# A change to a kernel

A Trainium2 kernel in raw Bass. Each change is traced through the code before it is run; then its result is given, and at the end why.

## The inputs

From the reference program:

~~~python
kernel_name = 'mk_adaln_attn_ffn_d1_seqx_r8_65ba74'
~~~

The reference program's inputs, by name, type and shape:

~~~text
x: float32 [4, 256, 256]
fside_BxSxS_0: float32 [4, 256, 256]
cond_512: float32 [4, 64]
L0_cond_w: float32 [256]
L0_cond_u: float32 [256]
L0_attn_Wq: float32 [256, 2048]
L0_attn_Wk: float32 [256, 512]
L0_attn_Wv: float32 [256, 512]
L0_attn_Wg: float32 [2048, 4]
L0_attn_Wd: float32 [512, 4]
L0_attn_Wo: float32 [2048, 256]
L0_cond2_w: float32 [256]
L0_cond2_u: float32 [256]
L0_ffn_gate_weight: float32 [64, 256]
L0_ffn_gate_up_weights: float32 [64, 256, 192]
L0_ffn_down_weights: float32 [64, 96, 256]
~~~

## The kernel

This version passes the check below. Parts that the changes do not touch are left out, as marked.

~~~python
from contextlib import ExitStack
import numpy as np
import concourse.bass as bass
from concourse import mybir
ALU = mybir.AluOpType
ACT = mybir.ActivationFunctionType
AX = mybir.AxisListType
F32 = mybir.dt.float32
F32R = mybir.dt.float32r
U32 = mybir.dt.uint32
I32 = mybir.dt.int32
SP_ENGINE = mybir.EngineType.SP
# ... lines 13 to 24 left out
def adaln_attn_ffn(nc, x_t, side_t, cond, wu_t, wq_l, wk_l, wv_l, wq_t, wv_t, wgd_l, wo_l, gw_t, experts, out):
    _, NB, CC, T = side_t.shape
    C = CC * P
    NT = NB * T
    NTB = NT // P
    TB = T // P
    HD = P
    H = wq_l.shape[2] // HD
    KV = wk_l.shape[2] // HD
    G = H // KV
# ... lines 35 to 37 left out
    I = I2 // 2
    TD = cond.shape[1]
    TOPK = 8
    SCALE = float(HD) ** -0.5
    NU = NB * KV
# ... lines 43 to 45 left out
    R = P // 2
# ... lines 47 to 60 left out
    with ExitStack() as ctx:
# ... lines 62 to 68 left out
        ps = ctx.enter_context(nc.psum_tensor("ps", [P, 8, BANK], F32))
# ... lines 70 to 99 left out
        gd = tiny("gd", [P, TB, 2 * KV])
        ge = tiny("ge", [P, TB, KV])
        gs = tiny("gs", [P, TB, KV])
        gb = tiny("gb", [P, TB, KV])
        bneg = tiny("bneg", [P, KV, TB])
# ... lines 105 to 129 left out
        euk = at("euk", [P, CC, T], take(2 * KIB))
        eukv = at("eukv", [P, CC, T], take(2 * KIB))
        nf = at("nf", [P, CC, T], take(2 * KIB))
        df = at("df", [P, CC, T], take(2 * KIB))
# ... lines 134 to 154 left out
        vf = [at(f"vf{i}", [P, TB, KV * HD], v_off[i]) for i in range(2)]
# ... lines 156 to 164 left out
        lg0 = [at(f"lg0_{i}", [P, G, P], r3 + 6 * KIB * i) for i in range(2)]
        lg1 = [at(f"lg1_{i}", [P, G, T], r3 + 6 * KIB * i + 2 * KIB) for i in range(2)]
# ... lines 167 to 176 left out
        rl, rrep, picked, rcomb, key = (at(n, [P, TB, NE], h0 + 2 * KIB + 512 * i)
# ... lines 178 to 181 left out
        before = at("before", [P, 3, NE], row_off)
        e_base = at("e_base", [P, NE], row_off + 768)
        pair_slot = at("pair_slot", [P, NTB, TOPK], row_off + 1024, U32)
        rtop = at("rtop", [P, TB, TOPK], row_off + 1280)
        rmx = at("rmx", [P, TB], row_off + 1344)
        rs8 = at("rs8", [P, TB], row_off + 1376)
        ri8 = at("ri8", [P, TB], row_off + 1408)
# ... lines 189 to 215 left out
        pairs = [at(f"pairs{r}", [P, NTB, C], w_off + 8 * KIB * r) for r in range(TOPK)]
# ... lines 217 to 229 left out
        dve_seq = sem("dve_seq")
# ... lines 231 to 233 left out
        cond_uv = sem("cond_uv")
        cond_scan = sem("cond_scan")
        cond_sum = sem("cond_sum")
# ... lines 237 to 268 left out
        pe_folded, y_copied = sem("pe_folded"), sem("y_copied")
        summed, y_ready, stored = sem("summed"), sem("y_ready"), sem("stored")
        def round_projs(u):
            b, n = divmod(u, KV)
            r = [("Q", u + 2, i) for i in range(2)] if u + 2 < NU else []
# ... lines 274 to 279 left out
        for j in first_projs + [j for u in range(NU) for j in round_projs(u)]:
            order[j] = len(order)
        jobs = [(0, 0), (0, 1), (0, 2), (1, 0), (0, 3), (1, 1), (1, 2), (1, 3)]
        job_no = {j: i for i, j in enumerate(jobs)}
        PARTS = 5
        round_jobs = [(c, b, part) for c, b in jobs[2:] for part in range(PARTS)]
# ... lines 286 to 291 left out
        QUICK = NB - 2
        quick_block = lambda t: t // TB == QUICK
        def routed_quick(u, step):
            return [b for b in routed(u, step) if b == QUICK]
        def routed_slow(u, step):
            return [b for b in routed(u, step) if b != QUICK]
        def sent_in(u):
            return [t for t, r in enumerate(block_round) if r == u]
# ... lines 300 to 309 left out
        pair_ld = [[wts_ld[2 * r + h] for h in range(2)] for r in range(TOPK)]
        wts_landing = 16 * (PER // 2)
        pair_landing = wts_landing + 16
# ... lines 313 to 333 left out
        HB = NTB // 2
        @block.sync
        def _(sp):
# ... lines 337 to 384 left out
            sp.wait_ge(scores, 3 * NU)
# ... lines 386 to 388 left out
            sp.wait_ge(out_done, NB + TB)
# ... lines 390 to 394 left out
            for d in range(NDBL):
# ... lines 396 to 403 left out
                if j < FIXED:
                    load_rows(d, [slice((2 * j + h) * CAP, (2 * j + h) * CAP + R) for h in range(2)])
                else:
# ... lines 407 to 409 left out
                    if m % AHEAD == 0:
                        _, r16 = nc.values_load_multi_w_load_instructions(
                            t_rows[0:1, 2 * m:2 * (m + AHEAD)], engines=[SP_ENGINE], min_val=0, max_val=NE * CAP - R,
                            skip_runtime_bounds_check_because="each is 0 or an expert's base plus at most its row count less one tile")
# ... lines 414 to 417 left out
            for r in range(TOPK):
# ... lines 419 to 423 left out
                for h in range(2):
                    sp.dma_start(pairs[r][:, h * HB:(h + 1) * HB],
                                 pair_d[k * NT:(k + 1) * NT].rearrange("(p b) c -> p b c", p=P)[:, h * HB:(h + 1) * HB]
                                 ).then_inc(pair_ld[r][h], 16)
            out_t = out.rearrange("b (j p) c -> p (b j) c", p=P)
            sp.wait_ge(y_ready, 1)
            sp.dma_start(out_t[:, 0:HB], x2tm[:, 0:HB]).then_inc(stored, 16)
            for i in range(2):
                sp.wait_ge(y_copied, i + 1)
                sp.dma_start(out_t[:, HB + 2 * i:HB + 2 * i + 2], pairs[0][:, HB + 2 * i:HB + 2 * i + 2]).then_inc(stored, 16)
            sp.wait_ge(stored, 48)
        @block.gpsimd
        def _(pool):
# ... lines 437 to 444 left out
            def cond_products(job):
# ... lines 446 to 448 left out
                nc.gpsimd.tensor_tensor(eukv[:], euk[:], vT[:, :, b * T:(b + 1) * T], ALU.mult).then_inc(cond_uv, 1)
            def cond_sums(job):
                n = job_no[job]
                pool.wait_ge(cond_scan, n + 1)
                pool.wait_ge(cond_uv, n + 1)
                nc.gpsimd.tensor_tensor(df[:], df[:], euk[:], ALU.add).then_inc(cond_sum, 1)
                nc.gpsimd.tensor_tensor(nf[:], nf[:], eukv[:], ALU.add).then_inc(cond_sum, 1)
# ... lines 456 to 468 left out
            def number_last_rows(t):
                r = rows[row_buf(t)]
                if t == LAST[1]:
                    pool.wait_ge(pt_done, 3 * NU)
# ... lines 473 to 485 left out
            def wq_low(n):
                pool.wait_ge(wq_hi, n + 1)
                w = slice(n * G * HD, (n + 1) * G * HD)
                nc.gpsimd.tensor_tensor(wql[:, :, w], wq_raw[:, :, w], f32(wqh[:, :, w]), ALU.subtract).then_inc(wq_lo, 1)
            pool.wait_ge(cond_scan, 1)
            cond_products((0, 0))
            pool.wait_ge(cond_uv, 1)
            nc.gpsimd.tensor_tensor(nf[:], nf[:], eukv[:], ALU.add).then_inc(cond_sum, 2)
# ... lines 494 to 499 left out
            cond_sums((0, 1))
            wq_low(3)
            nc.gpsimd.memset(zero[:], 0.0).then_inc(zeroed, 1)
            for u in range(NU):
                b, n = divmod(u, KV)
                for slot in round_parts(u):
                    for c, jb, part in slot:
                        if part == 0:
                            cond_products((c, jb))
                        if part == 2:
                            for t in sent_in(u):
# ... lines 511 to 517 stand in the diff
                    pool.wait_ge(x_added, 1)
                    nc.gpsimd.memset(tri[:], 0.0).then_inc(tri_zero, 1)
                    pool.wait_ge(tri_zero, 1)
                    nc.gpsimd.affine_select(out=tri[:], in_=tri[:], compare_op=ALU.is_ge, fill=1.0, base=0,
                                            pattern=[[-1, P]], channel_multiplier=1)
                    nc.gpsimd.memset(ones[:], 1.0)
                    nc.gpsimd.memset(before[:, 0, :], 0.0)
                    nc.gpsimd.iota(i_off[:], pattern=[[R, NMORE]], base=R, channel_multiplier=0, allow_small_or_imprecise_dtypes=True)
                    nc.gpsimd.iota(ei_row[:], pattern=[[CAP, NE], [R, NMORE]], base=0, channel_multiplier=0,
                                   allow_small_or_imprecise_dtypes=True)
                    nc.gpsimd.iota(ei_off[:], pattern=[[EW, NE], [0, NMORE]], base=0, channel_multiplier=0,
# ... lines 529 to 535 left out
                for t in sent_in(u):
                    if t == TB * QUICK:
# ... lines 538 to 561 left out
        def _(act):
            seq = [0]
            def link(ins):
                seq[0] += 1
                ins.then_inc(act_seq, 1)
                act.wait_ge(act_seq, seq[0])
            copy = lambda o_, i_, s=1.0: nc.scalar.activation(o_, i_, ACT.Copy, scale=s)
            def proj_hi_part(j):
# ... lines 570 to 573 left out
                if kind == "Q":
                    p3 = p.rearrange("p (m t) -> p m t", m=2)
                    copy(qh[:, 2 * h:2 * h + 2, :], p3[:, :, P:T], -SCALE)
                    copy(qf[:, 2 * h:2 * h + 2, :], p3[:, :, 0:P], -SCALE).then_inc(proj_hi, 1)
                elif kind == "K":
# ... lines 579 to 581 left out
                    copy(kf[:, 2 * h:2 * h + 2, :], p3[:, :, 0:P])
                    copy(kh[:, 2 * h:2 * h + 2, :], p3).then_inc(proj_hi, 1)
                elif kind == "V":
                    if h == 0:
                        copy(vf[i % 2][:, h, 0:BANK // 2], p[:, 0:BANK // 2]).then_inc(proj_hi, 1)
                    else:
                        copy(vf[i % 2][:, h, :], p)
                        copy(vh1[i % 2][:], p).then_inc(proj_hi, 1)
                elif kind == "G":
                    copy(gd[:], p[:, 0:TB * 2 * KV].rearrange("p (t e) -> p t e", t=TB)).then_inc(proj_hi, 1)
                    act.wait_ge(proj_lo, k + 1)
                    nc.scalar.activation(gs[:], ge[:], ACT.Exp).then_inc(gate_exp, 1)
                else:
                    if i > 0:
                        act.wait_ge(rows_stored, 32 * i)
                    copy(brow[:], p[0:8, 0:P]).then_inc(proj_hi, 1)
            def cond_exps(job):
                act.wait_ge(cond_in, job_no[job] + 1)
                nc.scalar.activation(ek[:], ek[:], ACT.Exp)
                nc.scalar.activation(euk[:], euk[:], ACT.Exp).then_inc(cond_exp, 1)
# ... lines 602 to 610 stand in the diff
                    ins.then_inc(norms, 1)
            def softmax_exp(u):
                for i in range(3):
                    act.wait_ge(logits, 3 * u + i + 1)
                    heads = range(G) if i == 0 else range(2 * (i - 1), 2 * i)
                    for h in heads:
                        t = (lg0 if i == 0 else lg1)[u % 2][:, h, :]
                        c = h if i == 0 else G + h
                        ins = nc.scalar.activation(t, t, ACT.Exp, bias=mneg[:, u % 2, c:c + 1], scale=-1.0,
                                                   accum_out=rsum[:, u % 2, c:c + 1])
                    ins.then_inc(exps, 1)
            def load_table(func, i):
                nc.scalar.activation(scrap[:, i:i + 1], tf[:, 0:1], func)
            def route_sig(b):
                act.wait_ge(x_added, b + 1)
                act.wait_ge(cond_uv, job_no[(1, b)] + 1)
                act.wait_ge(cond_scan, job_no[(1, b)] + 1)
                s_ = slice(b * T, (b + 1) * T)
                nc.scalar.activation(vT[:, :, s_], xT[:, :, s_], ACT.Sigmoid).then_inc(sig2_ready, 1)
            def sig_block(i):
                act.wait_ge(x_added, NB + i)
                act.wait_ge(cond_uv, job_no[(1, NB - 1)] + 1)
                act.wait_ge(cond_scan, job_no[(1, NB - 1)] + 1)
                s_ = slice(LAST[i] * P, (LAST[i] + 1) * P)
                nc.scalar.activation(vT[:, :, s_], xT[:, :, s_], ACT.Sigmoid).then_inc(sig2_ready, 1)
            def route_exp(b):
                act.wait_ge(rt_shift, b + (TB if b == NB - 1 else 1))
                nc.scalar.activation(rl[:], rl[:], ACT.Exp).then_inc(rt_exp, 1)
            def fill_rows(t):
                act.wait_ge(pad_set, 2)
                act.wait_ge(h2_turned, t + 1)
                if t == LAST[1]:
                    act.wait_ge(pt_done, 3 * NU)
                elif sent_ahead(t):
                    act.wait_ge(sent[t % 2], sent_ahead(t))
                copy(rows[row_buf(t)][:, :, 0:C], ps[:, turn_bank(t), 0:C].unsqueeze(1).to_broadcast([P, TOPK, C])).then_inc(rows_x, 1)
# ... lines 647 to 652 left out
            cond_exps((0, 0))
            act.wait_ge(ld_x, 16)
            for b in range(NB):
                s_ = slice(b * T, (b + 1) * T)
                nc.scalar.activation(sig[:, :, s_], xT[:, :, s_], ACT.Sigmoid).then_inc(sig_ready, 1)
            def wq_high(n):
                act.wait_ge(ld_wq, 16)
                w = slice(n * G * HD, (n + 1) * G * HD)
                copy(wqh[:, :, w], wq_raw[:, :, w]).then_inc(wq_hi, 1)
            act.wait_ge(gate_mix, 1)
            copy(gmix[:], ps[0:KV, 7, :].rearrange("p (s c) -> p s c", s=2)).then_inc(gmix_out, 1)
            act.wait_ge(gmix_turned, 1)
            copy(wgd[:].rearrange("p c (s n) -> p s c n", s=2),
# ... lines 666 to 673 left out
            cond_exps((0, 1))
            for j in first_projs[4:8]:
                proj_hi_part(j)
            softmax_exp(0)
            for j in first_projs[8:]:
                proj_hi_part(j)
            normalise(0)
            act.wait_ge(wq_lo, KV - 1)
            for u in range(NU):
                n = u % KV
                early, late = round_parts(u)
# ... lines 685 to 690 stand in the diff
                    proj_hi_part(j)
                if u == 0:
                    softmax_exp(1)
                for b in routed_quick(u, 1):
                    route_exp(b)
                for c, jb, part in early:
                    if part == 0:
                        cond_exps((c, jb))
                    if part == 4 and c == 0:
                        h_hi_part(jb)
                for b in routed(u, 0):
                    route_sig(b)
                for t in sent_in(u):
# ... lines 704 to 710 stand in the diff
                for j in projs[nq:] if n == 2 else []:
# ... lines 712 to 730 stand in the diff
            load_table(ACT.Sigmoid, 0)
            for i in range(TB):
                sig_block(i)
            load_table(ACT.Exp, 1)
            route_exp(NB - 1)
            for t in LAST:
                fill_rows(t)
            load_table(ACT.Silu, 2)
            def copy_turned(a):
                n = len(GROUPS[a])
                act.wait_ge(at_done, a + 1)
                if a >= 2:
                    act.wait_ge(dn_done, a - 1)
                copy(aT[a % 2][0:I, 0:n, :], ps[0:I, 4 + a % 2, 0:n * P].rearrange("p (k t) -> p k t", k=n)).then_inc(at_copied, 1)
# ... lines 745 to 751 left out
            def copy_out(a):
# ... lines 753 to 758 left out
                if n == 1:
                    copy(out_rows(d), ps[:, 6 + a % 2, 0:C]).then_inc(out_copied, 1)
                else:
                    copy(eout[:, d % NOUT:d % NOUT + n, :], ps[:, 6 + a % 2, 0:n * C].rearrange("p (k c) -> p k c", k=n)
# ... lines 763 to 768 left out
            def copy_down(g):
                for d in GROUPS[g]:
# ... lines 771 to 779 left out
                    if m % AHEAD == 0:
                        _, o8 = nc.values_load_multi_w_load_instructions(
                            t_off[0:1, 1, m:m + AHEAD], engines=[ACT_ENGINE], min_val=0, max_val=(NE - 1) * EW,
                            skip_runtime_bounds_check_because="each is 0 or an expert's number times the width of its weights")
# ... lines 784 to 787 left out
                    copy(copy_dn[m % NCOPY][0:I], wts[0:I, bass.ds(dn_off[m] + CC * I2, C)]).then_inc(dn_copied, 1)
            for k in range(NTB // 2):
                act.wait_ge(x2_turned, k + 1)
                copy(x2tm[:, 2 * k:2 * k + 2, :], ps[:, 6 + k % 2, :].rearrange("p (t c) -> p t c", t=2)).then_inc(x2_copied, 1)
# ... lines 792 to 796 left out
            for g in range(NR + 2):
# ... lines 798 to 805 left out
                if g == LATE_FROM:
                    act.wait_ge(rows_ld[LATE_BEHIND], 32)
                if LATE_FROM <= g < LATE_FROM + len(LATE_TWOS):
                    for i in range(next_two, next_two + LATE_TWOS[g - LATE_FROM]):
                        load_two(i)
                    next_two += LATE_TWOS[g - LATE_FROM]
                for a in outs:
                    copy_turned(a)
                for u in us:
                    silu(u)
                for a in outs:
# ... lines 817 to 825 stand in the diff
            def link(ins):
                seq[0] += 1
                ins.then_inc(dve_seq, 1)
                dve.wait_ge(dve_seq, seq[0])
            V = nc.vector
            f32 = lambda a: a.bitcast(F32)
            def cond_part(c, b, part):
                n = job_no[(c, b)]
                v = vT[:, :, b * T:(b + 1) * T]
                d = lambda cc: decay[:, c, cc, b:b + 1]
                if part == 0:
                    dve.wait_ge(ld_side[b], 16)
                    V.tensor_scalar(ek[:], v, EXP_CAP, None, ALU.min)
                    for cc in range(CC):
                        ucol = wu[:, 4 * c + 2 + cc:4 * c + 3 + cc]
                        ins = V.tensor_scalar(euk[:, cc, :], v[:, cc, :], ucol, EXP_CAP, ALU.add, ALU.min)
                    ins.then_inc(cond_in, 1)
                elif part == 1:
                    dve.wait_ge(cond_exp, n + 1)
                    link(V.tensor_tensor(ekv[:], ek[:], v, ALU.mult))
                    for cc in range(CC):
                        dd = d(cc).to_broadcast([P, T])
                        V.tensor_tensor_scan(out=nf[:, cc, :], data0=dd, data1=ekv[:, cc, :], initial=0.0, op0=ALU.mult, op1=ALU.add)
                        ins = V.tensor_tensor_scan(out=df[:, cc, :], data0=dd, data1=ek[:, cc, :], initial=0.0, op0=ALU.mult, op1=ALU.add)
                    link(ins)
                elif part == 2:
                    for cc in range(CC):
# ... lines 853 to 863 stand in the diff
                        V.tensor_tensor(hf[:, b % 2], nf[:], sig[:, :, b * T:(b + 1) * T], ALU.mult).then_inc(h_full, 1)
                    else:
                        link(V.scalar_tensor_tensor(out=sig[:, :, b * T:(b + 1) * T], in0=nf[:], scalar=ofac[:, b:b + 1], in1=df[:], op0=ALU.mult, op1=ALU.mult))
            def rev(a):
                return a[:, ::-1]
            def scan_back(c, b, cc):
                dd = decay[:, c, cc, b:b + 1].to_broadcast([P, T])
# ... lines 871 to 877 stand in the diff
                    ins = V.scalar_tensor_tensor(out=df[:, cc, :], in0=db_[:, cc, 1:T + 1], scalar=dd, in1=df[:, cc, :], op0=ALU.mult, op1=ALU.add)
                ins.then_inc(cond_scan, 1)
            def h_lo_part(b):
                dve.wait_ge(h_hi, b + 1)
                V.tensor_tensor(hl[:, b % 2], hf[:, b % 2], f32(hh[:, b % 2]), ALU.subtract).then_inc(h_lo, 1)
            def proj_lo_part(j):
                kind, i, h = j
                k = order[j]
                dve.wait_ge(proj_hi, k + 1)
                p = ps[:, k % 2, :]
                if kind == "Q":
                    s_ = slice(2 * h, 2 * h + 2)
                    V.scalar_tensor_tensor(out=ql[:, s_, :], in0=p.rearrange("p (m t) -> p m t", m=2)[:, :, P:T], scalar=-SCALE,
                                           in1=f32(qh[:, s_, :]), op0=ALU.mult, op1=ALU.subtract).then_inc(proj_lo, 1)
                elif kind == "K":
                    s_ = slice(2 * h, 2 * h + 2)
                    V.tensor_tensor(kl[:, s_, :], p.rearrange("p (m t) -> p m t", m=2), f32(kh[:, s_, :]),
                                    ALU.subtract).then_inc(proj_lo, 1)
                elif kind == "V":
# ... lines 897 to 900 left out
                elif kind == "G":
                    V.tensor_scalar(ge[:], gd[:, :, 0:KV], -1.0, SIG_CAP, ALU.mult, ALU.min).then_inc(proj_lo, 1)
                    dve.wait_ge(gate_exp, i + 1)
                    link(V.tensor_scalar(gs[:], gs[:], 1.0, None, ALU.add))
# ... lines 905 to 909 left out
                    V.scalar_tensor_tensor(out=bneg[:].rearrange("p n t -> p t n"), in0=gb[:], scalar=BIG, in1=gs[:],
                                           op0=ALU.add, op1=ALU.subtract).then_inc(bias_ready, 1)
# ... lines 912 to 918 left out
            def make_logits(u):
                b, n = divmod(u, KV)
                dve.wait_ge(bm_ready, 2 * (b + 1))
                for i in range(3):
                    dve.wait_ge(scores, 3 * u + i + 1)
                    heads = range(G) if i == 0 else range(2 * (i - 1), 2 * i)
                    for h in heads:
                        if i == 0:
                            s, t, m, c = ps[:, 2, h * P:(h + 1) * P], lg0[u % 2][:, h, :], bm0[b % 2][:, n, :], h
                        else:
                            s, t, m, c = ps[:, 2 + i, (h % 2) * T:(h % 2 + 1) * T], lg1[u % 2][:, h, :], bm1[b % 2][:, n, :], G + h
                        ins = V.tensor_tensor_reduce(t, s, m, 1.0, FLT_BIG, ALU.add, ALU.min, mneg[:, u % 2, c:c + 1])
                    ins.then_inc(logits, 1)
            def row_sums(u):
                dve.wait_ge(exps, 3 * u + 3)
                link(V.scalar_tensor_tensor(out=rsum[:, u % 2, 0:G], in0=mneg[:, u % 2, 0:G], scalar=float(T - P) / BIG,
                                            in1=rsum[:, u % 2, 0:G], op0=ALU.mult, op1=ALU.add))
                V.reciprocal(rinv[:, u % 2, :], rsum[:, u % 2, :]).then_inc(recips, 1)
            wide = lambda a: a.unsqueeze(2).to_broadcast([P, TB, NE])
            route_ps = ps[:, 2, 0:TB * NE].rearrange("p (t e) -> p t e", t=TB)
            def route_h(b):
                dve.wait_ge(sig2_ready, b + 1)
                s_ = slice(b * T, (b + 1) * T)
# ... lines 942 to 946 left out
            def route_pick(b):
                dve.wait_ge(consts_ready, 1)
                dve.wait_ge(rt_exp, b + 1)
                for t in range(TB):
                    ins = V.max(rtop[:, t, :], rl[:, t, :])
                link(ins)
                for t in range(TB):
# ... lines 954 to 956 left out
                for t in range(TB):
                    n = TB * b + t
                    V.tensor_tensor(before[:, (n + 1) % 3, :], before[:, n % 3, :], picked[:, t, :], ALU.add).then_inc(rt_pick, 1)
                    dve.wait_ge(rt_pick, n + 1)
                link(V.tensor_tensor(rrep[:], rl[:], picked[:], ALU.mult))
                link(V.tensor_reduce(rs8[:], rrep[:], AX.X, ALU.add))
                link(V.reciprocal(ri8[:], rs8[:]))
                link(V.tensor_tensor(rcomb[:], rrep[:], wide(ri8[:]), ALU.mult))
            def route_key(b):
                dve.wait_ge(pos_done, b + 1)
                V.scalar_tensor_tensor(out=key[:], in0=route_ps, scalar=1.0, in1=e_base[:].unsqueeze(1).to_broadcast([P, TB, NE]),
                                       op0=ALU.add, op1=ALU.add).then_inc(key_made, 1)
                dve.wait_ge(key_made, b + 1)
                link(V.tensor_tensor(key[:], key[:], picked[:], ALU.mult))
            def route_slots(b):
                for t in range(TB):
                    ins = V.max(ktop[:, TB * b + t, :], key[:, t, :])
                link(ins)
                hs = slice(TB * b, TB * (b + 1))
                link(V.tensor_scalar(pair_slot[:, hs], ktop[:, hs], -1.0, None, ALU.add))
            def route_rows(n):
                t = n % TB
# ... lines 979 to 989 left out
            V.tensor_reduce(tfsum[:], cond_b[:].rearrange("p (b d) -> p b d", b=NB), AX.X, ALU.add).then_inc(tf_sum, 1)
            dve.wait_ge(ld_wu, 16)
            cond_part(0, 0, 0)
            dve.wait_ge(tf_ready, 1)
            dve.wait_ge(dec_ready, 1)
            link(V.tensor_scalar(dfac[:], tf[:], 0.5, 0.5, ALU.mult, ALU.add))
            V.tensor_scalar(ofac[:], tf[:], 0.2, 0.8, ALU.mult, ALU.add)
# ... lines 997 to 1000 left out
            cond_part(0, 0, 1)
            scan_back(0, 0, 0)
            link(scan_back(0, 0, 1))
            for acc, scanned in ((df, db_), (nf, nb_)):
                for cc in range(CC):
                    ins = V.scalar_tensor_tensor(out=acc[:, cc, :], in0=scanned[:, cc, 1:T + 1], scalar=decay[:, 0, cc, 0:1],
                                                 in1=acc[:, cc, :], op0=ALU.mult, op1=ALU.add)
            link(ins)
            link(V.tensor_tensor(df[:], df[:], euk[:], ALU.add))
            V.tensor_scalar(df[:], df[:], 1e-8, None, ALU.max).then_inc(cond_scan, 1)
            dve.wait_ge(cond_scan, 1)
            link(V.reciprocal(df[:], df[:]))
            cond_part(0, 0, 4)
# ... lines 1014 to 1016 left out
            cond_part(0, 1, 0)
            for j in first_projs[4:6]:
                proj_lo_part(j)
            cond_part(0, 1, 1)
            for j in first_projs[6:8]:
                proj_lo_part(j)
            make_logits(0)
            scan_back(0, 1, 0)
            for j in first_projs[8:]:
                proj_lo_part(j)
            row_sums(0)
            join_scans(0, 1, scan_back(0, 1, 1))
            make_logits(1)
            cond_part(0, 1, 3)
            cond_part(0, 1, 4)
            for u in range(NU):
                b, n = divmod(u, KV)
# ... lines 1034 to 1039 stand in the diff
                    if t == TB * QUICK + 1:
                        route_rows(t)
                projs = round_projs(u)
                nq = 0 if u + 2 >= NU else 2
                for j in projs[:2]:
                    proj_lo_part(j)
                for c in routed_slow(u, 1):
                    route_shift(c)
# ... lines 1048 to 1054 stand in the diff
                    proj_lo_part(j)
                for c in routed_slow(u, 2):
                    route_key(c)
                for j in projs[nq:]:
                    proj_lo_part(j)
                if u + 2 < NU:
# ... lines 1061 to 1075 stand in the diff
                    link(V.tensor_tensor(xs, ps[:, 7, :].rearrange("p (m t) -> p m t", m=CC), xs, ALU.add))
                elif n == KV - 1:
                    dve.wait_ge(out_done, b + 1)
                    xs = xT[:, :, b * T:(b + 1) * T]
                    V.tensor_tensor(xs, ps[:, 7, :].rearrange("p (m t) -> p m t", m=CC), xs, ALU.add).then_inc(x_added, 1)
                if u == 0:
                    h_lo_part(1)
                for c, jb, part in early + late:
                    if part == 4 and c == 0:
                        h_lo_part(jb)
                if u + 2 < NU:
                    for c in routed_slow(u, 2):
                        route_slots(c)
                    for t in sent_in(u):
# ... lines 1090 to 1096 left out
            last_cols = lambda i: slice(LAST[i] * P, (LAST[i] + 1) * P)
            def add_block(i):
                dve.wait_ge(out_done, NB + i + 1)
                xs = xT[:, :, last_cols(i)]
                V.tensor_tensor(xs, ps[:, i, 0:CC * P].rearrange("p (m t) -> p m t", m=CC), xs, ALU.add).then_inc(x_added, 1)
# ... lines 1102 to 1109 left out
            def slots_block(i):
                dve.wait_ge(pos_done, NB + i)
                V.scalar_tensor_tensor(out=key[:, i, :], in0=last_ps(i), scalar=1.0, in1=e_base[:], op0=ALU.add,
                                       op1=ALU.add).then_inc(key_made, 1)
# ... lines 1114 to 1116 left out
                link(V.tensor_scalar(pair_slot[:, LAST[i], :], ktop[:, LAST[i], :], -1.0, None, ALU.add))
# ... lines 1118 to 1136 left out
            dve.wait_ge(pt_done, 3 * NU)
# ... lines 1138 to 1142 left out
            link(V.tensor_scalar(row_back[:], row_in[:], -1.0, float(R - 1), ALU.mult, ALU.add))
# ... lines 1144 to 1146 left out
            part = lambda h: slice(h * R, (h + 1) * R)
            for h in range(2):
                ins = V.tensor_scalar(valid[part(h), 0:FIXED], ps[part(h), 0, h:NE:2], row_in[part(h), 0:1], None, ALU.is_gt)
# ... lines 1150 to 1154 left out
            def tile_table(step):
# ... lines 1156 to 1158 left out
                elif step == 1:
                    V.tensor_tensor_scan(out=flat(t_left[:]), data0=ones[:, 0:1].to_broadcast([P, NE * NMORE]), data1=flat(t_has[:]),
                                         initial=0.0, op0=ALU.mult, op1=ALU.add)
                    link(V.tensor_tensor(ei_row[:], t_num[:], ei_row[:], ALU.add))
                    link(V.tensor_tensor(t_left[:], t_left[:], t_has[:], ALU.mult))
                elif step < 5:
# ... lines 1165 to 1169 left out
                else:
# ... lines 1171 to 1173 left out
                    for h in range(2):
                        ins = V.tensor_scalar(valid[part(h), FIXED:FIXED + EXTRA], ps[part(h), 5, P + h:2 * P:2], row_back[part(h), 0:1],
# ... lines 1176 to 1185 left out
            def find_rows(g):
                if GROUPS[g][0] == FIRST_EXTRA:
                    dve.wait_ge(cols_read, 2)
                for d in GROUPS[g]:
                    j = SEQ[d]
                    V.tensor_copy(wcol[:, d:d + 1], xrow[d % NROW][:, C:C + 1])
                    ins = V.scalar_tensor_tensor(out=dest[:, d:d + 1], in0=xrow[d % NROW][:, C + 1:C + 2], scalar=valid[:, j:j + 1],
                                                 in1=to_dump[:, j:j + 1], op0=ALU.mult, op1=ALU.add)
# ... lines 1194 to 1203 left out
            def copy_gate_up(g):
                for d in GROUPS[g]:
# ... lines 1206 to 1212 left out
                    if m % AHEAD == 0:
                        _, o8 = nc.values_load_multi_w_load_instructions(
                            t_off[0:1, 1, m:m + AHEAD], engines=[DVE_ENGINE], min_val=0, max_val=(NE - 1) * EW,
                            skip_runtime_bounds_check_because="each is 0 or an expert's number times the width of its weights")
# ... lines 1217 to 1221 left out
            for g in range(NR + 1):
# ... lines 1223 to 1235 left out
                if g == 0:
                    tile_table(0)
                    tile_table(1)
                elif g == 1:
                    tile_table(2)
                    tile_table(3)
                elif g == 2:
                    tile_table(4)
            for r in range(TOPK):
                dve.wait_ge(pair_ld[r][0], pair_landing)
                ins = V.tensor_tensor(x2tm[:, 0:HB], x2tm[:, 0:HB], pairs[r][:, 0:HB], ALU.add)
# ... lines 1247 to 1252 stand in the diff
                nc.tensor.matmul(o_, a[0], b_[0], start=start, stop=False)
                nc.tensor.matmul(o_, a[0], b_[1], start=False, stop=False)
                return nc.tensor.matmul(o_, a[1], b_[0], start=False, stop=stop)
            T_ = lambda o_, i_, n=P: nc.tensor.transpose(o_, i_, ident[0:n, 0:n])
            pe.wait_ge(ld_wgd, 16)
            for m in range(H):
                if m % G == 0:
                    pe.wait_ge(ld_wtq[m // G], 16)
                nc.tensor.matmul(ps[0:KV, 7, 0:C], wgd_sb[:, m, :], wT[:, m, :], start=(m == 0), stop=(m == H - 1))
            pe.wait_ge(ld_wvt, 16)
            for m in range(KV):
# ... lines 1264 to 1270 left out
            def proj(j):
# ... lines 1272 to 1279 left out
                if kind == "G":
                    pe.wait_ge(h_full, b + 1)
                    for t in range(TB):
# ... lines 1283 to 1285 left out
                elif kind == "B":
                    pe.wait_ge(bias_ready, b + 1)
                    ins = T_(p[0:8, 0:P], bneg[:].rearrange("p n t -> p (n t)"))
                elif kind == "V":
# ... lines 1290 to 1294 left out
                elif kind == "K":
# ... lines 1296 to 1302 left out
                else:
# ... lines 1304 to 1306 left out
                    for m in range(2):
                        head = (i % KV) * G + 2 * h + m
                        for cc in range(CC):
                            s_ = slice(head * HD, (head + 1) * HD)
# ... lines 1311 to 1313 left out
            def make_scores(u):
                b, n = divmod(u, KV)
                pe.wait_ge(proj_lo, order[("K", b, 0) if n == 0 and b else ("Q", u, 1)] + 1)
                for i in range(3):
# ... lines 1318 to 1323 left out
                            pe.wait_ge(key_made, c + 1)
                    if i == 1:
                        for t in sent_in(u - 2):
                            pe.wait_ge(rows_x, t + 1)
                    if i == 2 and u >= 2:
                        pe.wait_ge(pt_copied, 3 * (u - 2) + 3)
                    heads = range(G) if i == 0 else range(2 * (i - 1), 2 * i)
                    for h in heads:
                        if i == 0:
                            ins = nc.tensor.matmul(ps[:, 2, h * P:(h + 1) * P], qf[:, h, :], kf[:, n, :], start=True, stop=True)
                        else:
# ... lines 1335 to 1342 stand in the diff
                    elif u:
                        pe.wait_ge(ot_copied, 2 * (u - 1) + i + 1)
                    for h in range(G):
                        src = lg0[u % 2][:, h, :] if i == 0 else lg1[u % 2][:, h, (i - 1) * P:i * P]
                        ins = T_(ps[:, turned_bank[i], h * P:(h + 1) * P], src)
                    ins.then_inc(pt_done, 1)
            def weigh_values(u):
                b, n = divmod(u, KV)
                hd = slice(n * HD, (n + 1) * HD)
                vals, rest = vf[b % 2], (vh1[b % 2], vl1[b % 2])
# ... lines 1353 to 1363 left out
            def project_out(u):
# ... lines 1365 to 1370 left out
                for m in range(CC):
                    for h in range(G):
                        ins = nc.tensor.matmul(ps[:, 7, m * T:(m + 1) * T], wo_sb[:, n * G + h, m * P:(m + 1) * P], oT[:, h, :],
                                               start=(n == 0 and m == 0 and h == 0),
                                               stop=((n == KV - 1 or u == NU - 2) and m == CC - 1 and h == G - 1))
                if n == KV - 1 or u == NU - 2:
                    ins.then_inc(out_done, 1)
            def project_last(i):
                pe.wait_ge(ot_copied, 2 * (NU - 1) + i + 1)
# ... lines 1380 to 1385 left out
            def logits_block(i):
                pe.wait_ge(h2_full, NB + i)
                pe.wait_ge(key_made, NB - 1)
                pe.wait_ge(logits, 3 * NU)
# ... lines 1390 to 1399 left out
            def route_logits(b, u):
# ... lines 1401 to 1405 left out
                pe.wait_ge(logits, 3 * min(u + 1, NU - 1) + 1)
                for t in range(TB):
# ... lines 1408 to 1411 left out
            def route_positions(b, u):
                pe.wait_ge(consts_ready, 1)
                pe.wait_ge(rt_pick, TB * (b + 1))
                pe.wait_ge(logits, 3 * min(u + 1, NU - 1) + 1)
                for t in range(TB):
                    o_ = ps[:, 2, t * NE:(t + 1) * NE]
                    nc.tensor.matmul(o_, tri[:], picked[:, t, :], start=True, stop=False)
                    ins = nc.tensor.matmul(o_, ones[:], before[:, (TB * b + t) % 3, :], start=False, stop=True)
                ins.then_inc(pos_done, 1)
            def turn_block(t, u):
                pe.wait_ge(logits, 3 * min(u + 1, NU - 1) + turn_bank(t) - 1)
                if t:
                    pe.wait_ge(rows_x, t if turn_bank(t) == 3 else t - 1)
                for cc in range(CC):
                    ins = T_(ps[:, turn_bank(t), cc * P:(cc + 1) * P], vT[:, cc, t * P:(t + 1) * P])
                ins.then_inc(h2_turned, 1)
            for j in first_projs[:8]:
                proj(j)
            make_scores(0)
            for j in first_projs[8:]:
                proj(j)
            make_scores(1)
            for u in range(NU):
# ... lines 1435 to 1441 stand in the diff
                nq = 0 if u + 2 >= NU else 2
                for t in sent_in(u):
                    turn_block(t, u)
                for j in projs[:nq]:
                    proj(j)
                for c in routed_slow(u, 2):
# ... lines 1448 to 1453 stand in the diff
                if n == 2 and u != NU - 2:
                    project_out(u)
                if u + 2 < NU:
                    make_scores(u + 2)
                if n != 2 and u != NU - 1:
                    project_out(u)
                for c in routed_quick(u + 1, 2):
                    route_positions(c, u + 1)
            def turn_tokens(src, k, done):
                for t in range(2):
# ... lines 1464 to 1467 left out
            for i in range(TB):
                project_last(i)
            for i, t in enumerate(LAST):
                logits_block(i)
                turn_block(t, NU - 1)
            for i in range(TB):
# ... lines 1474 to 1499 left out
            def gate_up(u):
                for d in GROUPS[u]:
# ... lines 1502 to 1506 left out
                    if 0 <= m and m % AHEAD == 0:
                        _, o8 = nc.values_load_multi_w_load_instructions(
                            t_off[0:1, 0, m:m + AHEAD], engines=[PE_ENGINE], min_val=0, max_val=(NE - 1) * EW,
                            skip_runtime_bounds_check_because="each is 0 or an expert's number times the width of its weights")
# ... lines 1511 to 1515 left out
                for k, d in enumerate(GROUPS[u]):
# ... lines 1517 to 1522 left out
                    for cc in range(CC):
                        for h in range(2):
# ... lines 1525 to 1527 left out
                            elif h == 0:
# ... lines 1529 to 1534 left out
            def down(a):
# ... lines 1536 to 1538 left out
                for k, d in enumerate(GROUPS[a]):
# ... lines 1540 to 1543 left out
                    for h in range(2):
# ... lines 1545 to 1547 left out
                        elif h == 0:
# ... lines 1549 to 1557 left out
            for g in range(NR + 2):
# ... lines 1559 to 1561 left out
                for x in ROUNDS[g] if g < NR else []:
                    turn_rows(x)
                for a in outs:
                    turn_act(a)
                for u in ROUNDS[g - 1] if 1 <= g <= NR else []:
                    gate_up(u)
                for a in outs:
                    down(a)
                if g == TABLE_AT:
                    pe.wait_ge(cols_ready, 1)
                    pe.wait_ge(at_copied, g - 1)
# ... lines 1573 to 1586 stand in the diff
def laid_out(np_, inputs):
    by_row = lambda a: np_.ascontiguousarray(np_.reshape(a, (a.shape[0] // P, P, a.shape[1])).transpose(1, 0, 2))
    turned = lambda a: np_.ascontiguousarray(np_.transpose(a, (0, 2, 1)).reshape(a.shape[0], -1, P, a.shape[1]).transpose(2, 0, 1, 3))
    vecs = [inputs["L0_cond_w"], inputs["L0_cond_u"], inputs["L0_cond2_w"], inputs["L0_cond2_u"]]
    return {
        "x_t": by_row(np_.reshape(inputs["x"], (-1, inputs["x"].shape[2])).T),
        "side_t": turned(inputs["fside_BxSxS_0"]),
        "wu_t": np_.ascontiguousarray(np_.stack([np_.reshape(v, (-1, P)) for v in vecs]).reshape(-1, P).T),
        "wq_l": by_row(inputs["L0_attn_Wq"]),
        "wk_l": by_row(inputs["L0_attn_Wk"]),
        "wv_l": by_row(inputs["L0_attn_Wv"]),
# ... lines 1598 to 1627 left out
~~~

## The check

Each version is built for the chip and then run in the instruction-level simulator with its race detector on. The run must end, and the outputs must be finite and agree with the reference within bounds. A version can fail by a data race, a semaphore race, a deadlock, NaN or inf, wrong values, a read of memory that it has not written, or a refusal by the build. The simulator fills memory that was never written with NaN and refuses most reads of bytes that still belong to an earlier tile.

## Change 1, to the kernel above

~~~diff
--- before.py
+++ after.py
@@ -511,7 +511,8 @@
                                 if t == TB * QUICK:
                                     number_rows(t)
                                     send_rows(t, range(TOPK // 2))
-                            cond_sums((c, jb))
+                            if (c, jb) != jobs[-1]:
+                                cond_sums((c, jb))
                 if n == 1 and b + 1 < NB:
                     masks(b + 1)
                 if u == KV:
@@ -602,9 +603,9 @@
             def h_hi_part(b):
                 act.wait_ge(h_full, b + 1)
                 copy(hh[:, b % 2], hf[:, b % 2]).then_inc(h_hi, 1)
-            def normalise(u):
+            def normalise(u, parts=slice(0, 2)):
                 act.wait_ge(recips, u + 1)
-                for lg, c in ((lg0, 0), (lg1, G)):
+                for lg, c in ((lg0, 0), (lg1, G))[parts]:
                     for h in range(G):
                         t = lg[u % 2][:, h, :]
                         ins = copy(t, t, rinv[:, u % 2, c + h:c + h + 1])
@@ -685,6 +686,8 @@
                 for i in range(3):
                     act.wait_ge(pt_done, 3 * u + i + 1)
                     copy(pt[i][:], ps[:, turned_bank[i], :]).then_inc(pt_copied, 1)
+                    if u == NU - 1 and i == 0:
+                        fill_rows(TB * QUICK + 1)
                 projs = round_projs(u)
                 nq = 0 if u + 2 >= NU else 2
                 for j in projs[:nq]:
@@ -704,7 +707,7 @@
                     if t != TB * QUICK + 1:
                         fill_rows(t)
                 if u == NU - 2:
-                    normalise(u + 1)
+                    normalise(u + 1, slice(0, 1))
                 for i in range(2):
                     act.wait_ge(ot_done, 2 * u + i + 1)
                     copy(oT[:, :, i * P:(i + 1) * P], ps[:, 5 + i, :].rearrange("p (g q) -> p g q", g=G)).then_inc(ot_copied, 1)
@@ -712,19 +715,21 @@
                     proj_hi_part(j)
                 if u < NU - 2:
                     normalise(u + 1)
-                for t in sent_in(u):
-                    if t == TB * QUICK + 1:
-                        fill_rows(t)
+                elif u == NU - 2:
+                    normalise(u + 1, slice(1, 2))
                 for j in projs[nq:] if n != 2 else []:
                     proj_hi_part(j)
                 for b in routed_slow(u, 1):
                     route_exp(b)
+                for c, jb, part in late:
+                    if part == 0 and (c, jb) == jobs[-1]:
+                        cond_exps((c, jb))
                 if u + 2 < NU:
                     softmax_exp(u + 2)
                 if u == 0:
                     h_hi_part(1)
                 for c, jb, part in late:
-                    if part == 0:
+                    if part == 0 and (c, jb) != jobs[-1]:
                         cond_exps((c, jb))
                     if part == 4 and c == 0:
                         h_hi_part(jb)
@@ -817,9 +822,6 @@
                     copy_out(a)
                 for u in us:
                     copy_down(u)
-            for i in range(2):
-                act.wait_ge(pe_folded, i + 1)
-                copy(pairs[0][:, HB + 2 * i:HB + 2 * i + 2], ps[:, i, :].rearrange("p (b c) -> p b c", b=2)).then_inc(y_copied, 1)
         @block.vector
         def _(dve):
             seq = [0]
@@ -853,11 +855,19 @@
                         ins = scan_back(c, b, cc)
                     join_scans(c, b, ins)
                 elif part == 3:
-                    dve.wait_ge(cond_sum, 2 * n + 1)
+                    if (c, b) == jobs[-1]:
+                        dve.wait_ge(cond_scan, n + 1)
+                        link(V.tensor_tensor(df[:], df[:], euk[:], ALU.add))
+                    else:
+                        dve.wait_ge(cond_sum, 2 * n + 1)
                     link(V.tensor_scalar(df[:], df[:], 1e-8, None, ALU.max))
                     link(V.reciprocal(df[:], df[:]))
                 else:
-                    dve.wait_ge(cond_sum, 2 * (n + 1))
+                    if (c, b) == jobs[-1]:
+                        dve.wait_ge(cond_uv, n + 1)
+                        link(V.tensor_tensor(nf[:], nf[:], eukv[:], ALU.add))
+                    else:
+                        dve.wait_ge(cond_sum, 2 * (n + 1))
                     if c == 0:
                         link(V.scalar_tensor_tensor(out=nf[:], in0=nf[:], scalar=ofac[:, b:b + 1], in1=df[:], op0=ALU.mult, op1=ALU.mult))
                         dve.wait_ge(sig_ready, b + 1)
@@ -871,7 +881,8 @@
                 V.tensor_tensor_scan(out=rev(nb_[:, cc, 0:T]), data0=dd, data1=rev(ekv[:, cc, :]), initial=0.0, op0=ALU.mult, op1=ALU.add)
                 return V.tensor_tensor_scan(out=rev(db_[:, cc, 0:T]), data0=dd, data1=rev(ek[:, cc, :]), initial=0.0, op0=ALU.mult, op1=ALU.add)
             def join_scans(c, b, scanned):
-                link(scanned)
+                if scanned is not None:
+                    link(scanned)
                 for cc in range(CC):
                     dd = decay[:, c, cc, b:b + 1]
                     V.scalar_tensor_tensor(out=nf[:, cc, :], in0=nb_[:, cc, 1:T + 1], scalar=dd, in1=nf[:, cc, :], op0=ALU.mult, op1=ALU.add)
@@ -1034,6 +1045,9 @@
                 early, late = round_parts(u)
                 for c in routed_quick(u, 1):
                     route_shift(c)
+                for part in early:
+                    if part == (*jobs[-1], 1):
+                        cond_part(*part)
                 if 0 < u < NU - 2:
                     row_sums(u + 1)
                 for t in sent_in(u):
@@ -1048,7 +1062,8 @@
                 for c in routed_quick(u, 1):
                     route_pick(c)
                 for part in early:
-                    cond_part(*part)
+                    if part != (*jobs[-1], 1):
+                        cond_part(*part)
                 if u == 0:
                     row_sums(1)
                 for j in projs[2:nq]:
@@ -1061,15 +1076,23 @@
                     make_logits(u + 2)
                 for c in routed_quick(u, 0):
                     route_h(c)
+                if u == NU - 3:
+                    for cc in range(CC):
+                        ins = scan_back(*jobs[-1], cc)
+                    link(ins)
                 for c in routed_quick(u + 1, 2):
                     route_key(c)
                     route_slots(c)
+                if u == NU - 3:
+                    row_sums(u + 2)
+                for c in routed_quick(u + 1, 2):
                     for t in sent_in(u):
                         route_rows(t)
                 if u == NU - 3:
-                    row_sums(u + 2)
+                    join_scans(*jobs[-1], None)
                 for part in late:
-                    cond_part(*part)
+                    if part != (*jobs[-1], 2):
+                        cond_part(*part)
                 if u == NU - 1:
                     dve.wait_ge(out_done, NB)
                     xs = xT[:, :, b * T:(b + 1) * T]
@@ -1247,6 +1270,12 @@
                 if r + 1 < TOPK:
                     link(ins)
             ins.then_inc(y_ready, 1)
+            dve.wait_ge(pair_ld[TOPK - 1][1], pair_landing)
+            for i in range(2):
+                dve.wait_ge(pe_folded, i + 1)
+                blocks = slice(HB + 2 * i, HB + 2 * i + 2)
+                V.tensor_tensor(pairs[0][:, blocks], ps[:, i, :].rearrange("p (b c) -> p b c", b=2), pairs[TOPK - 1][:, blocks],
+                                ALU.add).then_inc(y_copied, 1)
         @block.tensor
         def _(pe):
             def mm3(o_, a, b_, start, stop):
@@ -1335,8 +1364,8 @@
                             ins = mm3(ps[:, 2 + i, (h % 2) * T:(h % 2 + 1) * T], (qh[:, h, :], ql[:, h, :]), (kh[:, n, :], kl[:, n, :]),
                                       True, True)
                     ins.then_inc(scores, 1)
-            def turn_probs(u):
-                for i in range(3):
+            def turn_probs(u, parts=range(3)):
+                for i in parts:
                     pe.wait_ge(norms, 2 * u + (1 if i == 0 else 2))
                     if i == 2:
                         pe.wait_ge(logits, 3 * min(u + 2, NU))
@@ -1435,7 +1464,7 @@
                 n = u % KV
                 for c in routed_quick(u, 1):
                     route_logits(c, u)
-                turn_probs(u)
+                turn_probs(u, range(3) if u < NU - 1 else range(1))
                 for c in routed_slow(u, 1):
                     route_logits(c, u)
                 projs = round_projs(u)
@@ -1448,6 +1477,7 @@
                     route_positions(c, u)
                 if u == NU - 1:
                     project_out(u - 1)
+                    turn_probs(u, range(1, 3))
                 weigh_values(u)
                 for j in projs[nq:]:
                     proj(j)
@@ -1573,14 +1603,14 @@
                     for k in range(3):
                         ins = T_(ps[:, 5, k * P:(k + 1) * P], t_cols[:, k:k + 1].to_broadcast([P, P]))
                     ins.then_inc(cols_turned, 1)
-            for r in range(-1, TOPK):
+            for r in range(-1, TOPK - 1):
                 if r >= 0:
                     pe.wait_ge(pair_ld[r][1], pair_landing)
                 for i in range(2):
                     terms = x2tm if r < 0 else pairs[r]
                     ins = nc.tensor.matmul(ps[:, i, :], ident[:], terms[:, HB + 2 * i:HB + 2 * i + 2].rearrange("p b c -> p (b c)"),
-                                           start=(r < 0), stop=(r == TOPK - 1))
-                    if r == TOPK - 1:
+                                           start=(r < 0), stop=(r == TOPK - 2))
+                    if r == TOPK - 2:
                         ins.then_inc(pe_folded, 1)
 _INS = ['x_t', 'side_t', 'cond_512', 'wu_t', 'wq_l', 'wk_l', 'wv_l', 'wq_t', 'wv_t', 'wgd_l', 'wo_l', 'gw_t', 'experts']
 _OUTS = [((4, 256, 256), 'float32')]
~~~

### Trace

Step 1. The hunks, in order.
- Pool: `cond_sums` is skipped for `jobs[-1]`, which is (1,3), job 7. `cond_sum` loses two increments.
- ACT: `normalise` takes `parts`.
- ACT, u=NU-1: `fill_rows(TB*QUICK+1)` comes after the first `pt` copy, and its old place is removed.
- ACT: the NU-2 normalise is split in two around the `oT` copies.
- ACT: `cond_exps((1,3))` moves ahead of `softmax_exp`.
- ACT tail: the `pairs[0]` copies are removed.
- DVE parts 3 and 4: the last job does its own adds.
- DVE: `join_scans` accepts None. Part 1 of the last job moves earlier. Its scans, join and `row_sums(u+2)` are reordered at NU-3.
- DVE tail: adds PSUM banks 0/1 to `pairs[TOPK-1]`.
- PE: `turn_probs` is split at NU-1. The fold loses its r=7 term.

Step 2. Sizes. T=256, P=128, TB=2, NB=4, so QUICK=2 and the delayed row block is t=5. `n == 2` paired with `u != NU-2`, and `n == KV-1`, fit KV=4 and NU=16. Six round jobs times five parts give 30 parts. `round_parts` is left out. The u==NU-3 code fits two parts a round: round 12 holds (1,2,4) early and (1,3,0) late, round 13 holds (1,3,1) and (1,3,2), round 14 holds (1,3,3) and (1,3,4). The new code needs exactly that placing.

Step 3. Does the missing `cond_sum` starve a wait? Jobs 0 to 6 reach 14. Job 7 would have waited for 15 and 16, and both waits are now in the `else` arms. Pool's hidden lines in `cond_products` could at most want the previous job's sums, 2·7=14; they are not printed. No printed wait asks for more.

Step 4. Are the replaced adds ordered? Part 3 waits `cond_scan` 8, incremented by the last instruction of `join_scans(1,3)`, so the df and nf joins are complete. `euk` comes from ACT, and part 1 already waited `cond_exp` 8. Part 4 waits `cond_uv` 8, Pool's `eukv` product, issued at part 0 in round 12. Each add is linked before the next instruction reads df or nf. Pool no longer touches df or nf for this job, so no second writer remains. For c=1 the result goes to `sig`, as before.

Step 5. `cond_exps((1,3))` before `softmax_exp(14)` in round 12: is there a cycle? It waits `cond_in` 8, from DVE's late part 0. DVE first runs `make_logits(14)`, which needs scores from PE. PE's `make_scores(14)` needs `pt_copied` 39 and `rows_x` for sent_in(12), both issued by ACT earlier in round 12. `route_h` needs `sig2_ready`, also issued earlier by ACT. DVE's wait on exps of 14 sits in `row_sums(14)`, round 13. There is no cycle.

Step 6. Part 1 at the head of DVE round 13. It needs `cond_exp` 8, now issued in ACT's round 12. It overwrites nf, df and ekv, whose last readers were job (1,2) parts 2 to 4, linked, in round 12 or before. Its skip in the later early loop uses the same tuple `(1,3,1)`, so it runs once.

Step 7. Scans at u=13. `scan_back` for cc=0,1 writes nb_ and db_; the last is linked. `join_scans(..., None)` then reads them after route_key, route_slots, `row_sums(15)` and route_rows. Part 2 is skipped in late. nb_ and db_ are now live across `route_key`; their addresses are left out. `key` is placed at `h0 + 2 * KIB + 512 * i`, a different named region from nf and df; whether nb_ or db_ overlaps it is not printed.

Step 8. `row_sums(15)` before `route_rows(4)`. It waits `exps` 48, from ACT's `softmax_exp(15)` in round 13. Before it ACT runs `fill_rows(4)`, which waits `pad_set`, `h2_turned` 5 and earlier sends, none from `route_rows(4)`. No hang there.

Step 9. norms. The increment sits inside the pair loop, so slice(0,1) gives 31 and slice(1,2) gives 32. PE's `turn_probs(15, range(1))` waits 31, then parts 1 and 2 wait 32. The second half is issued in ACT's round 14 after the oT copies and needs only `recips` 16, from row_sums(15) in round 13.

Step 10. `fill_rows(5)` moved. Could PE need `rows_x` 6 before it? `make_scores(15)` waits on sent_in(13). If 5 were there this would hang. DVE calls `route_rows(5)` at the start of its round, after its slots, which are made at the end of round 13 under `routed_quick(u + 1, 2)`. So 5 belongs to round 14 or 15. ACT waits `h2_turned` 6: PE issues `turn_block(5)` either in round 14 or in round 15 right after the single turn_probs part. That block waits `rows_x` of at most 5, from fill_rows(4) in an earlier round. Both cases clear.

Step 11. Is the source bank overwritten meanwhile? turn_probs part 2 writes the bank that scores part i=2 uses, bank 4, as its `pt_copied` guard shows. `turn_block` has no `pt_copied` wait, while the i=1 score, bank 3, waits `rows_x`. So block 5 sits in bank 3. No scores follow round 13, and the next bank-3 turn waits `rows_x` t. A block 5 in bank 4 would already have overwritten untaken probabilities in the earlier order. `turn_bank` itself is left out.

Step 12. PE round 15: part 0, `project_out(14)`, parts 1 and 2, weigh_values. project_out(14) needs oT copies numbered 29 and 30, issued in ACT round 14. Then ACT's `pt_done` 47 and 48 waits are met, with fill_rows(5) already cleared. DVE's `out_done` 4 comes from project_out(14). Pool may wait on rows_x 6 longer, but the last cond job no longer depends on Pool sums, so DVE runs on. `pt_done` 3*NU waits still see 48 only once all parts are finished.

Step 13. Tail. PE folds x2tm and pairs[0..6]: start at r=-1, stop and `pe_folded` at r=6. DVE adds pairs[7] after `pair_ld[7][1]` reaches pair_landing, so all eight terms count once. The view of bank i is [P,2,256], matching `pairs[..][:, blocks]`. One PSUM tensor input only, which the Trainium skill's "PSUM — Partial Sum Buffer" allows, with fp32 output in SBUF. Writing pairs[0] blocks 4..5 follows PE's r=0 read: matmuls complete in program order, by "TensorE: Matmul & The Clock Gate", and `pe_folded` 1 is a later one. DVE reads bank 0 while PE may write bank 1, which are different banks. SP still waits `y_copied` 1 and 2, and ACT's removed waits had no other consumer.

Step 14. Weighing. No printed line gives a fault. The riskiest access is ACT's late read of block 5's turned bank, closed by `pe.wait_ge(rows_x, t if turn_bank(t) == 3 else t - 1)` and by the absence of scores after round 13. The residual risk is an unseen alias of nb_ or db_, or a hidden wait. The forecast is a pass.

Verdict before the run: it passes the check (chance of passing: 87 in 100).

### Result

The version passed the check. It also gave the right result on a Trainium2 chip.

## Why change 1 passed

A near version failed with a data race:

~~~text
RaceCondition: Single-core race (core 0)
READ(df_92) without proper synchronization with prior op WRITE(df_92) which is DVE instruction #641, but this READ is only synchronized with DVE instructions through #639.
Prior Instruction I-5131 : DVE TensorScalarPtr out=[dt.float32@df_92_set:[[512, 128], [1, 256]]] in=[dt.float32@dbk_94_set+1:[[528, 128], [1, 256]], dt.float32@decay_59_set+11:[[16, 128], [1, 1]], dt.float32@df_92_set:[[512, 128], [1, 256]]] op0=AluOpType.mult reverse0=False op1=AluOpType.add reverse1=False apply_transpose=False is_tensor_scalar_addr=False is_scalar_tensor_tensor=True is_tensor_tensor_scan=False negate_second_output=False 
[cut]
~~~

From that version to this one:

~~~diff
--- before.py
+++ after.py
@@ -857,4 +857,5 @@
                 elif part == 3:
                     if (c, b) == jobs[-1]:
+                        dve.wait_ge(cond_scan, n + 1)
                         link(V.tensor_tensor(df[:], df[:], euk[:], ALU.add))
                     else:
~~~

The easiest break is the replaced sum for `jobs[-1]`. `cond_sums` ran on Pool behind `pool.wait_ge(cond_scan, n + 1)`. Its add to `df` now runs on DVE, in a part after `join_scans`, which writes `df` and ends in `ins.then_inc(cond_scan, 1)` with no `link`. DVE issue order alone does not make those writes readable. The VectorE page states that the DRAIN does not make a same-engine read-after-write safe.

The line that keeps it right is `dve.wait_ge(cond_scan, n + 1)`. Here n is 7, so it waits for 8, and the eighth increment rides on the last join instruction. The add to `nf` in part 4 comes after this wait too.

The near version lacks only that line. Its message names a READ of `df_92` against DVE instruction #641, I-5131, with DVE synchronised only through #639. That write has `dbk_94` and `decay_59_set+11` as inputs. With c=1 and b=3, offset 11 is cc=0, so it is the `df` join of the last job. The cut message does not print the reader, but the first read of `df` after that join, and the one the missing line guards, is `V.tensor_tensor(df[:], df[:], euk[:], ALU.add)`. The deciding rule comes from the message and the VectorE page: a DVE read of a DVE result needs a semaphore wait or an explicit drain between the two. The near version on a chip: not run.

The trace in hindsight. The forecast was right. Step 4 decided it: it tied the `df` add to `cond_scan` 8 on the last join instruction, and counted job 7 correctly. The recounts agree, among them `pt_copied` 39, `exps` 48, `norms` 31 and 32, `out_done` 4, and the round placing of parts. Step 14 ranked the turned bank of block 5 as riskiest, while the near failure lay in the place step 4 had closed. Steps 2, 3, 7, 10, 11 and 12 rested partly on left-out lines: `round_parts`, `cond_products`, the addresses of nb_ and db_, the rounds in `sent_in`, `turn_bank` and Pool's waits. The pass settles these doubts for the simulator; the right result on the chip is a separate observation.

To carry over. When an addition moves from Pool onto the DVE that produced its input, check that the wait Pool held on the producer's semaphore moves with it, since DVE program order does not cover a read of an unlinked DVE write.
